# A change to a kernel

A Trainium2 kernel in raw Bass. Each change is traced through the code before it is run; then its result is given, and at the end why.

## The inputs

The reference program's inputs, by name, type and shape:

~~~text
x: float32 [1250, 1024]
src: int32 [20000]
dst: int32 [20000]
L0_gnn_W: float32 [1024, 1024]
L0_gnn_a: float32 [1, 2048]
L0_mix_w_query_left: float32 [1024, 1024]
L0_mix_w_query_right: float32 [1024, 1024]
L0_mix_w_key: float32 [1024, 1024]
L0_mix_w_value: float32 [1024, 1024]
L0_ffn_gate_W: float32 [1024, 8]
L0_ffn_gate_b: float32 [8]
L0_ffn_expert_W: float32 [8, 1024, 1024]
L0_ffn_expert_b: float32 [8, 1024]
~~~

## The kernel

This version passes the check below. Parts that the changes do not touch are left out, as marked.

~~~python
from contextlib import ExitStack
import concourse.bass as bass
from concourse import mybir
def gps_layer(nc, x, src, dst, gnn_W, gnn_a, w_ql, w_qr, w_key, w_value, gate_W, gate_b, expert_W, expert_b, out):
    f32, f32r = mybir.dt.float32, mybir.dt.float32r
    f16, bf16 = mybir.dt.float16, mybir.dt.bfloat16
    i32, i16, u8 = mybir.dt.int32, mybir.dt.int16, mybir.dt.uint8
    ALU, ACT, AX = mybir.AluOpType, mybir.ActivationFunctionType, mybir.AxisListType
    P = 128
    N, D = x.shape
    E = src.shape[0]
    NE = expert_b.shape[0]
    NT = (N + P - 1) // P
    KB = D // P
    HALF = 512
    NH = D // HALF
    MB = HALF // P
    ROWS = [min(P, N - t * P) for t in range(NT)]
    EP = 125
    EC = E // EP
    assert EP * EC == E
    NB = 7
    GSH = 8
    GS = 1 << GSH
    NGR = (N + GS - 1) // GS
    NBK = NGR * NT
    NC = (E + NBK * (P - 1)) // P
    NC = (NC + 15) // 16 * 16
    TB = 2
    NTK = NC // TB
    NEG_SLOPE, GNN_EPS, LN_EPS, GATE_EPS, W_THRES, TOPK = 0.1, 1e-5, 1e-5, 1e-4, 0.1, 2
    NBLK = (TOPK * N + NE * P) // P
    NSLOT = NBLK + 2
    AT_ONCE = 3
    F32_MAX = 3.4028234e38
    QC = []
# ... lines 37 to 39 left out
    QW = max(w for _, w in QC)
    assert sum(w for _, w in QC) == N and N % 2 == 0
    base = (nc.sbuf_base + 31) // 32 * 32
    RING, BIG, ACC, RAW, QT, SMALL = 0, 16384, 36864, 47104, 49152, 52224
    ctx = ExitStack()
    with ctx:
        def at(name, word, shape, dt=f32):
            return nc.alloc_sbuf_tensor_at(name, shape, dt, offset=base + 4 * word)
        small_at = [SMALL]
        def small(name, shape, dt=f32):
            words = 1
            for s in shape[1:]:
                words *= s
            if dt == f16:
                words = (words + 1) // 2
            t = at(name, small_at[0], shape, dt)
            small_at[0] += (words + 7) // 8 * 8
            assert base + 4 * small_at[0] <= nc.sbuf_usable_end
            return t
        def sem(name):
            return ctx.enter_context(nc.semaphore(name))
# ... lines 61 to 67 left out
        UPPER = [sum(KB - i for i in range(m)) * P for m in range(KB)]
        NUP = UPPER[-1] + P
        LOWER = {}
# ... lines 71 to 73 left out
        NLOW = len(LOWER) * P
# ... lines 75 to 84 left out
        A = ACC
# ... lines 86 to 88 left out
        X = A + 6144
        qs = at("qs", X, [P, 3, QW])
        HR = 6
        HOT = X + 1664
# ... lines 93 to 95 left out
        CNT = A + 8960
        cnt = at("cnt", CNT, [P, NGR, NT, GS], i16)
        assert X + 3 * QW <= HOT and X + 3 * HALF <= HOT and HOT + HR * GS // 2 + HR * P // 2 <= CNT and CNT + NBK * GS // 2 <= SMALL
        hs = at("hs", X, [P, 4, HALF])
        tab_i = at("tab_i", X + 2048, [P, NC], i32)
# ... lines 101 to 106 left out
        TAIL = BIG + 2 * KB * N
# ... lines 108 to 110 left out
        off_i = at("off_i", TAIL + GS // 2 + NC, [P, P], i32)
        assert TAIL + GS // 2 + NC + P <= ACC and NC <= 2 * P
        run8 = at("run8", RING + 14336, [P, NBK, EC], u8)
        R1 = RING + 13312
# ... lines 115 to 117 left out
        HB = NT // 2
# ... lines 119 to 123 left out
        col_i = at("col_i", BIG + 17408 + HB * EC + EC, [P, EC], i32)
        assert 17408 + HB * EC + 2 * EC <= 20480
        tri = at("tri", RAW - 1024, [P, P])
        BS = 64
        assert NBK <= BS - NGR
        ends = at("ends", RAW - 896, [P, NGR, NT + 1])
        tot = at("tot", RAW - 832, [P, NBK])
# ... lines 131 to 136 left out
        below = at("below", RAW - 448, [P, 2, NBK])
        assert NBK * EC <= 8000 and ACC + 2 * NUP <= RAW - 1024
        ATT_N = NT * P
        att_at = [(X + 1536, A + 4096, A + 4096 + ATT_N), (RING, RING + ATT_N, RING + 2 * ATT_N)]
        att = [at(f"att{i}", att_at[i][0], [P, NT, P]) for i in range(2)]
        att_hi = [at(f"att_hi{i}", att_at[i][1], [P, NT, P], f32r) for i in range(2)]
        att_lo = [at(f"att_lo{i}", att_at[i][2], [P, NT, P], f32r) for i in range(2)]
        assert A + 4096 + 2 * ATT_N <= X + HALF and X + 1536 + ATT_N <= CNT
        R2 = RING + 3 * ATT_N
        hp = at("hp", R2, [P, 2, D])
# ... lines 147 to 153 left out
        att_part = at("att_part", R3 + KB * NE + 2 * P, [P, NT // 2, P])
        assert NT == 10 and R3 + KB * NE + 2 * P + NT // 2 * P <= BIG
        e_hi = [at("e_hi0", BIG, [P, KB, D], f32r), at("e_hi1", RING, [P, KB, D], f32r)]
        e_lo = [at("e_lo0", BIG + KB * D, [P, KB, D], f32r), at("e_lo1", RING + KB * D, [P, KB, D], f32r)]
        e_raw = [at(f"e_raw{k}", BIG + 2 * KB * D + (k + MB) % KB * D, [P, D]) for k in range(KB)]
        assert BIG + 2 * KB * D + MB * D == A and MB * D == 4096
        EX = BIG + 3 * KB * D
        gx = at("gx", EX, [P, D])
# ... lines 162 to 164 left out
        bias = at("bias", EX + 4 * D, [P, 2, D])
        assert EX + 6 * D <= RAW
        pad_r = at("pad_r", SMALL - HALF, [P, NE, P], f16)
        pad_c = at("pad_c", EX + 3 * D + HALF, [P, NE, NSLOT], f16)
        G = RAW
        def gate(name, shape, dt=f32):
            nonlocal G
            words = 1
            for d in shape[1:]:
                words *= d
            if dt in (f16, bf16):
                words = (words + 1) // 2
            t = at(name, G, shape, dt)
            G += (words + 7) // 8 * 8
            assert G <= SMALL - HALF
            return t
        g_p = gate("g_p", [P, NT, NE])
# ... lines 182 to 207 left out
        YB = G
# ... lines 209 to 217 left out
        row_of = at("row_of", RAW + 2 * NT * NE, [P, NH, NSLOT], i32)
        assert NH * NSLOT <= NT * NE
        ident = small("ident", [P, P])
        ones = small("ones", [P, P])
        stats = small("stats", [P, 2, 6])
        mvx = small("mvx", [P, 2, 2])
# ... lines 224 to 232 left out
        SH = small_at[0]
# ... lines 234 to 260 left out
        ps = ctx.enter_context(nc.psum_tensor("ps", [P, 8, HALF], f32))
        kv_d = nc.dram_tensor("kv_d", (D, D), f32).ap()
        mix_d = nc.dram_tensor("mix_d", (N, D), f32).ap()
        xn2_d = nc.dram_tensor("xn2_d", (N, D), f32).ap()
        h_d = nc.dram_tensor("h_d", (N, D), f32).ap()
        q_d = nc.dram_tensor("q_d", (D, N), f32).ap()
        al_d = nc.dram_tensor("al_d", (NT * P, 1), f32).ap()
        tab_d = nc.dram_tensor("tab_d", (P * NC, 1), i32).ap()
        def half(w, h):
            return w.rearrange("(k p) n -> p k n", p=P)[:, :, h * HALF:(h + 1) * HALF]
        CH = [half(w_value, 0), half(w_key, 0), half(w_key, 1), half(w_value, 1), half(w_key, 0), half(w_key, 1),
              half(gnn_W, 0), half(gnn_W, 1)]
        C_W, C_END = 6, 8
        NQ = 2 * KB
        def q_unit(i):
            return (w_ql, w_qr)[i % 2].rearrange("(k p) n -> p k n", p=P)[:, :, i // 2 * P:(i // 2 + 1) * P]
        UNITS = 4
        owner, first = [], {}
        def phase(name, owners):
            first[name] = len(owner)
            owner.extend(owners)
        G_PIECES = []
# ... lines 283 to 289 left out
        LOW_KEYS = list(LOWER)
        LOW_BANKS = [LOW_KEYS[i:i + 4] for i in range(0, len(LOW_KEYS), 4)]
# ... lines 292 to 296 left out
        XT_ORDER = [6, 7, 0, 1, 2, 3, 4, 5, 8, 9]
        XT_AHEAD = 5
        xt_of, h_of = {}, {}
        def xt_jobs(t):
            xt_of[t] = len(owner)
            owner.extend(["dve"] * 2)
# ... lines 303 to 309 left out
        XT_LAST = xt_of[XT_ORDER[-1]] + 1
# ... lines 311 to 315 left out
        def tr_jobs(t):
            tr_job[t] = len(owner)
            owner.extend(["act"] * 2)
# ... lines 319 to 327 left out
        def gnn_half(t, h):
            return gnn_job[t] + (2 * h if t == NT - 1 else h)
        def gnn_sum(t):
            return gnn_job[t] + (1 if t == NT - 1 else 2)
        def released(n):
            return (s_free_act if owner[n] == "act" else s_free_dve), owner[:n + 1].count(owner[n])
        def h_job(h, t):
            return h_of[t] if h == 0 else first["H1"] + t
        def q_job(i, c):
            return first["Q"] + 3 * i + c
        def mix_job(t, h):
            return first["MIX"] + NH * t + h
# ... lines 340 to 372 left out
        s_gate_used, s_gate, s_gexp = sem("s_gate_used"), sem("s_gate"), sem("s_gexp")
# ... lines 374 to 390 left out
        GNN_END = gnn_job[NT - 1] + 3
        FIRST_LO = 3
        AHEAD = [4] + [5] * (NE - 2)
        MID = (P - 1) / 2
        ROUND = 1.5 * 2 ** 23
        TICK_FIRST = 4
        def tick_slots(j):
            per_job = 2
            return range(min(NTK, per_job * max(0, j - TICK_FIRST)), min(NTK, per_job * max(0, j + 1 - TICK_FIRST)))
        SPLITS = {("T", 0): {0: 1, 1: 1, 4: 1, 5: 1}, ("KV", 0): {0: 2, 1: 1, 2: 1, 4: 2, 5: 1, 6: 1},
                  ("T", 1): {1: 1, 2: 1, 3: 1, 4: 1}, ("KV", 1): {0: 2, 1: 1, 2: 1, 4: 2, 5: 1, 6: 1}}
        LOADS = [2, 0, 1, 1, 2, 0, 1, 1]
        NORMS = [[], [0], [1, 2], [3, 4], [5], [6], [7, 8], [9]]
        def splits(stage, h, m):
            return SPLITS[stage, h].get(m, 0)
        TICK_JOBS = TICK_FIRST + (NTK + 1) // 2
        assert TICK_JOBS <= 3 * NQ + 2 * NH * 2
        @block.sync
        def _(sp):
            def load_unit(u):
                c, r = divmod(u, UNITS)
                if u >= 2:
                    sp.wait_ge(s_wlo, u - 1)
                sp.dma_start(w_raw[:, u % 2], CH[c][:, 2 * r:2 * r + 2, :]).then_inc(s_raw[u % 2], 16)
# ... lines 415 to 421 left out
            def load_x(tiles):
                for t in tiles:
                    sp.dma_start(acc[0:ROWS[t], t, :], x[t * P:t * P + ROWS[t], :]).then_inc(s_x[t], 16)
# ... lines 425 to 428 left out
            for h in range(NH):
                for m in range(KB):
# ... lines 431 to 436 left out
                    if h == 1 and m == 0:
                        load_x(range(3, NT))
                    sp.wait_ge(s_free_dve, released(first[f"KV{h}"] + m)[1])
                    sp.dma_start(kv_d[m * P:(m + 1) * P, h * HALF:(h + 1) * HALF], kv_out[:, m % 4]).then_inc(s_kvs[m % 4], 16)
                if h == 0:
# ... lines 442 to 449 left out
            def load_q(i):
                sp.dma_start(q_in[i % 3][:, :, :], q_unit(i)).then_inc(s_q[i % 3], 16)
# ... lines 452 to 454 left out
            for h in range(NH):
                for t in range(NT):
                    n, w = NT * h + t, ROWS[t]
                    sp.wait_ge(*released(h_job(h, t)))
                    sp.dma_start(h_d[t * P:t * P + w, h * HALF:(h + 1) * HALF], hs[0:w, n % 4, :]).then_inc(s_hst[n % 4], 16)
            sp.wait_ge(s_scat, 16 * EC)
            sp.dma_start(tab_i[:, :], tab_d.rearrange("(p c) o -> p (c o)", c=NC)).then_inc(s_tabr, 16)
            sp.wait_ge(s_alsum, 1)
            sp.dma_start(al_d.rearrange("(t p) o -> p (t o)", p=P), al[:, :], allow_slow_non_contiguous=True).then_inc(s_ald, 16)
            for s in s_kvs:
                sp.wait_ge(s, 16 * 2 * NH)
            def load_tile(t):
                i, w = NQ + t, ROWS[t]
                for c, (lo, n) in enumerate(QC):
                    if lo < t * P + w and t * P < lo + n:
                        sp.wait_ge(s_qs[c], 16 * KB)
                sp.dma_start(q_in[i % 3][:, :, 0:w], q_d.rearrange("(b p) n -> p b n", p=P)[:, :, t * P:t * P + w]).then_inc(s_q[i % 3], 16)
            for i in range(NQ):
                for c, (lo, w) in enumerate(QC):
                    if i % 2 == 1:
                        sp.wait_ge(*released(q_job(i, c)))
                        sp.dma_start(q_d[i // 2 * P:(i // 2 + 1) * P, lo:lo + w], qs[:, c, 0:w]).then_inc(s_qs[c], 16)
                    if i == NQ - 1 and c == 0:
# ... lines 478 to 486 left out
            def load_residual(j):
                t, h = divmod(j, NH)
                if j >= 2:
                    sp.wait_ge(s_ms[j % 2], 16 * (j // 2))
                sp.dma_start(xm[0:ROWS[t], j % 2, :], x[t * P:t * P + ROWS[t], h * HALF:(h + 1) * HALF]).then_inc(s_xr[j % 2], 16)
# ... lines 492 to 503 left out
            for t in range(NT):
# ... lines 505 to 507 left out
                for h in range(NH):
                    sp.wait_ge(*released(mix_job(t, h)))
                    j = NH * t + h
                    sp.dma_start(mix_d[t * P:t * P + ROWS[t], h * HALF:(h + 1) * HALF], xm[0:ROWS[t], j % 2, :]).then_inc(s_ms[j % 2], 16)
# ... lines 512 to 518 left out
            def load_expert(e, rows, running=None):
                for k in rows:
                    if running is not None and k == AT_ONCE:
                        sp.wait_ge(s_gx, first_block[running] * 16 + 32)
                    if e >= 1:
                        sp.wait_ge(s_elo, KB * (e - 1) + k + 1)
                    sp.dma_start(e_raw[k][:, :], expert_W[e, k * P:(k + 1) * P, :]).then_inc(s_er[k], 16)
            def load_bias(e):
                sp.dma_start(bias[:, e % 2, :], expert_b[e:e + 1, :].partition_broadcast(P)).then_inc(s_bias[e % 2], 16)
            def load_target(t):
                sp.wait_ge(s_z, t - 1)
                sp.dma_start(al_bc[:, t % 2, :], al_d[t * P:(t + 1) * P, :].rearrange("p o -> o p").partition_broadcast(P)).then_inc(s_alb[t % 2], 16)
# ... lines 531 to 569 left out
        def _(pool):
            nc.gpsimd.memset(ident[:, :], 0.0).then_inc(s_pool, 1)
            nc.gpsimd.memset(ones[:, :], 1.0).then_inc(s_const, 1)
            pool.wait_ge(s_pool, 1)
            nc.gpsimd.affine_select(out=ident[:, :], in_=ident[:, :], compare_op=ALU.not_equal, fill=1.0,
                                    base=0, pattern=[[-1, P]], channel_multiplier=1).then_inc(s_const, 1)
            nc.gpsimd.iota(rank[:, :], [[-1, NE]], base=NE, channel_multiplier=0,
                           allow_small_or_imprecise_dtypes=True).then_inc(s_const, 1)
            nc.gpsimd.memset(tab_0[:, :], 0).then_inc(s_tz0, 1)
            nc.gpsimd.memset(hexp[:, :], -0.5).then_inc(s_pool, 1)
# ... lines 580 to 590 left out
            nc.gpsimd.iota(chunk_no[:, :], [[P, 2]], base=0, channel_multiplier=1,
                           allow_small_or_imprecise_dtypes=True).then_inc(s_tri, 1)
            pool.wait_ge(s_tz, 16)
            pool.wait_ge(s_pos, 1)
# ... lines 595 to 597 left out
            nc.gpsimd.iota(iota_g[:, :], [[1, GS]], base=1, channel_multiplier=0,
                           allow_small_or_imprecise_dtypes=True).then_inc(s_ig, 1)
            def sum_tiles(t):
                pool.wait_ge(s_att, t + 1)
# ... lines 602 to 627 left out
            nc.gpsimd.iota(tok[:, :], [[P, NT]], base=0, channel_multiplier=1,
                           allow_small_or_imprecise_dtypes=True).then_inc(s_tri2, 1)
            nc.gpsimd.iota(io16[:, :], [[1, P]], base=0, channel_multiplier=0,
                           allow_small_or_imprecise_dtypes=True).then_inc(s_tri2, 1)
            for i in range(2):
                pool.wait_ge(s_xn2d[i], 16 * (NT // 2))
                pool.wait_ge(s_x2s[i], 16 * (NT // 2))
            steps = [0]
            def step(i):
                steps[0] += 1
                i.then_inc(s_step, 1)
                pool.wait_ge(s_step, steps[0])
            G = nc.gpsimd
# ... lines 641 to 648 left out
            def gather_rows(index):
                nc.gpsimd.indirect_dma_start(out=gx[:, :], out_offset=None, in_=xn2_d,
                                             in_offset=bass.IndirectOffsetOnAxis(ap=index, axis=0)).then_inc(s_gx, 16)
# ... lines 652 to 692 left out
        def _(act):
            def split_hi(u):
                c, r = divmod(u, UNITS)
                act.wait_ge(s_raw[u % 2], 16 * (u // 2 + 1))
                if c >= 2 and r == 0 and c in ring_free:
                    act.wait_ge(s_full, ring_free[c])
                nc.scalar.copy(w_hi[c % 2][:, 2 * r:2 * r + 2, :], w_raw[:, u % 2]).then_inc(s_whi, 1)
            def evac(n, dst_ap, rows=P, cols=HALF):
                act.wait_ge(s_full, n + 1)
                i = nc.scalar.copy(dst_ap, ps[0:rows, n % NB, 0:cols])
                if owner[n] == "act":
                    i.then_inc(s_free_act, 1)
                else:
                    i.then_inc(s_hi, 1)
            act.wait_ge(s_const, 1)
            nc.scalar.activation(warm[:, :], ones[:, 0:1], ACT.Sqrt)
            act.wait_ge(s_const, 3)
            for t in range(NT):
# ... lines 711 to 739 left out
            def xt_high(t):
                for g in range(2):
                    w = ROWS[t]
                    n = xt_of[t] + g
                    act.wait_ge(s_full, n + 1)
                    nc.scalar.copy(xt_hi[:, MB * g:MB * g + MB, t * P:t * P + w],
                                   ps[:, n % NB, :].rearrange("p (b c) -> p b c", c=P)[:, :, 0:w]).then_inc(s_hi, 1)
            for t in XT_ORDER[:XT_AHEAD]:
                xt_high(t)
            def q_hi_split(i):
                act.wait_ge(s_q[i % 3], 16 * (i // 3 + 1))
                w = P if i < NQ else ROWS[i - NQ]
                nc.scalar.copy(q_hi[i % 3][:, :, 0:w], q_in[i % 3][:, :, 0:w]).then_inc(s_qhi, 1)
# ... lines 753 to 782 left out
            def h_split(t):
                act.wait_ge(s_x[t], 48)
                nc.scalar.copy(h_hi[0:ROWS[t], t, :], h_in[0:ROWS[t], t, :]).then_inc(s_hhi, 1)
# ... lines 786 to 798 left out
            def nodes_out(i):
                w = ROWS[i]
                act.wait_ge(s_rsum, i + 1)
                if i >= 1:
                    act.wait_ge(s_x2, i)
                for h in range(NH):
                    n = gnn_half(i, h)
                    act.wait_ge(s_full, n + 1)
                    c = slice(h * HALF, (h + 1) * HALF)
                    nc.scalar.activation(hneg[0:w, c], ps[0:w, n % NB, :], ACT.Exp, scale=rsum[0:w, i:i + 1])
                    nc.scalar.activation(hp[0:w, i % 2, c], ps[0:w, n % NB, :], ACT.Copy, bias=1.0,
                                         scale=rsum[0:w, i:i + 1]).then_inc(s_free_act, 1)
            def gate_in(i):
                w = ROWS[i]
                if i >= 2:
                    act.wait_ge(s_gate_used, i - 1)
                for g in range(2):
                    n = tr_job[i] + g
                    act.wait_ge(s_full, n + 1)
                    nc.scalar.copy(xg[:, i % 2, MB * g:MB * g + MB, 0:w],
                                   ps[:, n % NB, :].rearrange("p (b c) -> p b c", c=P)[:, :, 0:w]).then_inc(s_free_act, 1)
# ... lines 820 to 833 left out
            def expert_hi(e, rows):
                for k in rows:
                    act.wait_ge(s_er[k], 16 * (e + 1))
                    nc.scalar.copy(e_hi[e % 2][:, k, :], e_raw[k][:, :]).then_inc(s_ehi, 1)
            def block_hi(i, g):
                act.wait_ge(s_tr, i * 2 + (g + 1))
                nc.scalar.copy(lt_hi[:, MB * g:MB * g + MB, :],
                               ps[:, 4 + g, :].rearrange("p (b c) -> p b c", c=P)).then_inc(s_lhi, 1)
# ... lines 842 to 879 left out
        def _(dve):
            chained = [0]
            def link(i):
                chained[0] += 1
                i.then_inc(s_chain, 1)
                dve.wait_ge(s_chain, chained[0])
            def split_lo(u):
                c, r = divmod(u, UNITS)
                dve.wait_ge(s_whi, u + 1)
                nc.vector.tensor_tensor(w_lo[c % 2][:, 2 * r:2 * r + 2, :], w_raw[:, u % 2],
                                        w_hi[c % 2][:, 2 * r:2 * r + 2, :].bitcast(f32), ALU.subtract).then_inc(s_wlo, 1)
            hi_count = [0]
            def evac_lo(n, dst_ap, src_ap, hi_ap):
                hi_count[0] += 1
                dve.wait_ge(s_hi, hi_count[0])
                nc.vector.tensor_tensor(dst_ap, src_ap, hi_ap.bitcast(f32), ALU.subtract).then_inc(s_free_dve, 1)
            def norm_stats(t):
                w, v = ROWS[t], mvx[0:ROWS[t], t % 2, :]
                dve.wait_ge(s_x[t], 16)
                for g in range(2):
                    i = nc.vector.bn_stats(stats[0:w, g, :], acc[0:w, t, g * HALF:(g + 1) * HALF])
                link(i)
                link(nc.vector.bn_aggr(v, stats[0:w, :, :].rearrange("p a b -> p (a b)")))
                nc.vector.tensor_copy(mean[0:w, t:t + 1], v[:, 0:1])
                nc.vector.tensor_scalar(v[:, 1:2], v[:, 1:2], LN_EPS, None, ALU.add).then_inc(s_var, 1)
                dve.wait_ge(s_var, t + 1)
            def normalise(t):
                w = ROWS[t]
                dve.wait_ge(s_sd, t + 1)
                link(nc.vector.reciprocal(nt2[0:w, :], sdx[0:w, t % 2:t % 2 + 1]))
                link(nc.vector.scalar_tensor_tensor(nt1[0:w, :], nt2[0:w, :], nt2[0:w, :], mvx[0:w, t % 2, 1:2], ALU.mult, ALU.mult))
                link(nc.vector.tensor_scalar(nt1[0:w, :], nt1[0:w, :], -0.5, 1.5, ALU.mult, ALU.add))
                link(nc.vector.tensor_tensor(rstd[0:w, t:t + 1], nt1[0:w, :], nt2[0:w, :], ALU.mult))
                nc.vector.tensor_scalar(acc[0:w, t, :], acc[0:w, t, :], mean[0:w, t:t + 1], rstd[0:w, t:t + 1],
                                        ALU.subtract, ALU.mult).then_inc(s_xn, 1)
# ... lines 915 to 930 left out
            V = nc.vector
            def gram_lo(i):
                m, lo, w = G_PIECES[i]
                off, n = UPPER[m] + lo - m * P, first["G"] + i
                evac_lo(n, gu_lo[:, off:off + w], ps[:, n % NB, 0:w], gu_hi[:, off:off + w])
            e_ = slice(0, EP)
            def scan_group(g):
                b = slice(g * NT, (g + 1) * NT)
                dve.wait_ge(s_in, g + 1)
                flat = in8[e_, b, :].rearrange("p a b -> p (a b)")
                V.tensor_tensor_scan(run8[e_, b, :].rearrange("p a b -> p (a b)"), flat, flat, 0.0, ALU.add, ALU.max)
# ... lines 942 to 980 left out
            def edge_places(v):
                b = slice(v * HB, (v + 1) * HB)
                o = place_sum if v == 0 else place
                if v == 1:
                    dve.wait_ge(s_tz, 16)
                link(V.tensor_tensor(o[e_, :, :], run8[e_, b, :], place0[e_, b].unsqueeze(2).to_broadcast([EP, HB, EC]), ALU.add))
                link(V.tensor_tensor(o[e_, :, :], o[e_, :, :], in8[e_, b, :], ALU.mult))
                if v >= 1:
                    link(V.tensor_tensor(place_sum[e_, :, :], place_sum[e_, :, :], place[e_, :, :], ALU.add))
            def edge_addresses():
                V.tensor_scalar(src_i[e_, :], src_i[e_, :], GS - 1, None, ALU.bitwise_and)
                link(V.tensor_scalar(dst_i[e_, :], dst_i[e_, :], P - 1, None, ALU.bitwise_and))
                link(V.scalar_tensor_tensor(val_i[e_, :], src_i[e_, :], float(P), dst_i[e_, :], ALU.mult, ALU.add))
                V.tensor_scalar(val_i[e_, :], val_i[e_, :], 1.0, None, ALU.add)
                link(V.tensor_reduce(pos_f[e_, :], place_sum[e_, :, :].rearrange("p a b -> p b a"), AX.X, ALU.add))
                link(V.tensor_copy(col_i[e_, :], pos_f[e_, :]))
                V.tensor_scalar(addr_i[e_, :], col_i[e_, :], P - 1, None, ALU.bitwise_and)
                link(V.tensor_scalar(col_i[e_, :], col_i[e_, :], P.bit_length() - 1, None, ALU.logical_shift_right))
                V.scalar_tensor_tensor(addr_i[e_, :], addr_i[e_, :], float(NC), col_i[e_, :], ALU.mult, ALU.add).then_inc(s_pos, 1)
                dve.wait_ge(s_pos, 1)
# ... lines 1001 to 1030 left out
            def xt_low(t):
                for g in range(2):
                    w = ROWS[t]
                    n = xt_of[t] + g
                    if t == XT_ORDER[0] and g == 1:
                        for b in range(4):
                            dve.wait_ge(s_kvs[b], 16 * 2 * NH)
                    evac_lo(n, xt_lo[:, MB * g:MB * g + MB, t * P:t * P + w],
                            ps[:, n % NB, :].rearrange("p (b c) -> p b c", c=P)[:, :, 0:w],
                            xt_hi[:, MB * g:MB * g + MB, t * P:t * P + w])
# ... lines 1041 to 1044 left out
            def q_lo_split(i):
                dve.wait_ge(s_qhi, i + 1)
                w = P if i < NQ else ROWS[i - NQ]
                V.tensor_tensor(q_lo[i % 3][:, :, 0:w], q_in[i % 3][:, :, 0:w], q_hi[i % 3][:, :, 0:w].bitcast(f32),
                                ALU.subtract).then_inc(s_qlo, 1)
# ... lines 1050 to 1052 left out
            for h in range(NH):
                for t in range(NT):
                    w, n = ROWS[t], NT * h + t
                    c = slice(h * HALF, (h + 1) * HALF)
                    dve.wait_ge(*released(h_job(h, t)))
                    link(V.tensor_tensor_reduce(out=a_junk[0:w, :], in0=hs[0:w, n % 4, :], in1=a_bc[0:w, c], scale=1.0,
                                                scalar=0.0, op0=ALU.mult, op1=ALU.add, accum_out=al2[0:w, h, t:t + 1]))
# ... lines 1060 to 1080 left out
            REGS = 8
            offset = {}
            def hot(b, j):
                q = TB * b + j
                s = q % HR
                if j == 0 and b >= HR // TB:
                    dve.wait_ge(s_counted, b - HR // TB + 1)
                if q == 0:
                    dve.wait_ge(s_ig, 1)
                    for x in s_hst:
                        dve.wait_ge(x, 16 * (NH * NT // 4))
                V.tensor_scalar(hot_s[:, s, :], iota_g[:, :], s_tab[:, q:q + 1], None, ALU.is_equal)
                V.tensor_scalar(hot_d[:, s, :], iota_g[:, 0:P], d_tab[:, q:q + 1], None, ALU.is_equal).then_inc(s_hot, 1)
# ... lines 1094 to 1110 left out
            def ticks_start(j):
                before, after = tick_slots(j - 1), tick_slots(j + 1)
                for x in range(TB):
                    if len(before) > 1:
                        add(before[1], x)
                    if len(after) > 0:
                        hot(after[0], x)
            def ticks_middle(j):
                now, after = tick_slots(j), tick_slots(j + 1)
                for x in range(TB):
                    if len(after) > 1:
                        hot(after[1], x)
                    if len(now) > 0:
                        add(now[0], x)
            def q_product(j):
                i, c = divmod(j, 3)
                if i % 2 == 1:
                    n, w = q_job(i, c), QC[c][1]
                    dve.wait_ge(s_full, n + 1)
                    dve.wait_ge(s_free_act, released(q_job(i - 1, c))[1])
                    V.tensor_tensor(qs[:, c, 0:w], ps[:, n % NB, 0:w], qs[:, c, 0:w], ALU.mult).then_inc(s_free_dve, 1)
            for i in range(NQ):
# ... lines 1133 to 1148 left out
            def scores(t):
                z = att[t % 2][:, :, :]
                dve.wait_ge(s_alb[t % 2], 16 * (t // 2 + 1))
                if t == 1:
                    dve.wait_ge(s_full, first["GNN"])
                if t >= 2:
                    dve.wait_ge(s_atthi, t - 1)
                    dve.wait_ge(s_attlo, t - 1)
                    dve.wait_ge(s_sum, t - 1)
                link(nc.vector.tensor_tensor(z, al_bc[:, t % 2, :].unsqueeze(1).to_broadcast([P, NT, P]),
                                             ar[:, :].unsqueeze(2).to_broadcast([P, NT, P]), ALU.add))
                nc.vector.scalar_tensor_tensor(z, z, NEG_SLOPE, z, ALU.mult, ALU.max).then_inc(s_z, 1)
            def weights(t):
                w, z = ROWS[t], att[t % 2][:, :, :]
                dve.wait_ge(s_e, t + 1)
                if t == 0:
                    dve.wait_ge(s_cadd, NC)
                g, c = divmod(t * P, GS)
                nc.vector.scalar_tensor_tensor(z[:, :, 0:w], z[:, :, 0:w], F32_MAX, cnt[:, g, :, c:c + w],
                                               ALU.min, ALU.mult).then_inc(s_att, 1)
            def att_split(t):
                dve.wait_ge(s_atthi, t + 1)
                nc.vector.tensor_tensor(att_lo[t % 2][:, :, :], att[t % 2][:, :, :], att_hi[t % 2][:, :, :].bitcast(f32),
                                        ALU.subtract).then_inc(s_attlo, 1)
            def h_split(t):
                dve.wait_ge(s_hhi, t + 1)
                nc.vector.tensor_tensor(h_lo[0:ROWS[t], t, :], h_in[0:ROWS[t], t, :], h_hi[0:ROWS[t], t, :].bitcast(f32),
                                        ALU.subtract).then_inc(s_hlo, 1)
            def mix_add(j):
                t, h = divmod(j, NH)
                w, n = ROWS[t], mix_job(t, h)
                dve.wait_ge(s_xr[j % 2], 16 * (j // 2 + 1))
                dve.wait_ge(s_full, n + 1)
                nc.vector.tensor_tensor(xm[0:w, j % 2, :], ps[0:w, n % NB, :], xm[0:w, j % 2, :], ALU.add).then_inc(s_free_dve, 1)
# ... lines 1183 to 1202 left out
            for t in range(NT + 2):
                if 1 <= t < NT:
                    att_split(t)
                if 2 <= t < NT + 2:
                    i = t - 2
                    w = ROWS[i]
                    n = gnn_sum(i)
                    dve.wait_ge(s_full, n + 1)
                    rs = rsum[0:w, i:i + 1]
                    nc.vector.tensor_scalar(rs, ps[0:w, n % NB, 0:1], GNN_EPS, None, ALU.add).then_inc(s_free_dve, 1)
                    dve.wait_ge(s_free_dve, released(n)[1])
                    nc.vector.reciprocal(rs, rs).then_inc(s_rsum, 1)
                if t + 1 < NT:
                    scores(t + 1)
                if 2 <= t < NT + 2:
                    pieces = [(NH - 1, slice(0, D))] if i < NT - 1 else [(h, slice(h * HALF, (h + 1) * HALF)) for h in range(NH)]
                    x2v = x_in[0:w, i % 2, :]
                    for h, c in pieces:
                        hv = hp[0:w, i % 2, c]
                        dve.wait_ge(s_free_act, released(gnn_half(i, h))[1])
                        link(nc.vector.scalar_tensor_tensor(hv, hneg[0:w, c], 1.0, hv, ALU.min, ALU.max))
                        dve.wait_ge(s_mx[i % 2], 16 * (i // 2 + 1))
# ... lines 1225 to 1250 left out
            def expert_lo(e, rows):
                for k in rows:
                    dve.wait_ge(s_ehi, KB * e + k + 1)
                    V.tensor_tensor(e_lo[e % 2][:, k, :], e_raw[k][:, :], e_hi[e % 2][:, k, :].bitcast(f32),
                                    ALU.subtract).then_inc(s_elo, 1)
# ... lines 1256 to 1265 left out
            def over_experts(v):
                return v.unsqueeze(2).to_broadcast([P, NT, NE])
            def over_tiles(v):
                return v.unsqueeze(1).to_broadcast([P, NT, NE])
            def over_ends(v):
                return v.unsqueeze(2).to_broadcast([P, NE, NT])
            S = sc[:, :, :]
# ... lines 1273 to 1277 left out
            def choose(pick, scores, top):
                link(V.tensor_tensor(g_key[:, :, :], scores, over_experts(top), ALU.is_ge))
                link(V.tensor_tensor(g_key[:, :, :], g_key[:, :, :], over_tiles(rank[:, :]), ALU.mult))
                link(V.tensor_reduce(g_t[:, :], g_key[:, :, :], AX.X, ALU.max))
                link(V.tensor_tensor(pick, g_key[:, :, :], over_experts(g_t[:, :]), ALU.is_equal))
# ... lines 1283 to 1311 left out
            def token_rows(c):
                return V.tensor_tensor(tok_r[:, c * NT:(c + 1) * NT, :], io_mid[:, :].unsqueeze(1).to_broadcast([P, NT, P]),
                                       p_lo[:, c, :].unsqueeze(2).to_broadcast([P, NT, P]), ALU.is_equal)
# ... lines 1315 to 1330 left out
            def block_lo(i, g):
                dve.wait_ge(s_lhi, i * 2 + (g + 1))
                V.tensor_tensor(lt_lo[:, MB * g:MB * g + MB, :], ps[:, 4 + g, :].rearrange("p (b c) -> p b c", c=P),
                                lt_hi[:, MB * g:MB * g + MB, :].bitcast(f32), ALU.subtract).then_inc(s_llo, 1)
# ... lines 1335 to 1362 left out
            for e in range(NE):
# ... lines 1364 to 1370 left out
                        dve.wait_ge(s_sum2, i * 2 + (1 + h))
                        dve.wait_ge(s_mm, i * 3 + (1 + 2 * h))
                        V.tensor_tensor(yb[:, c], ps[:, h, :], bias[:, e % 2, c], ALU.add).then_inc(s_ye, 1)
                        block_lo(i + 1, h)
                if e + 1 < NE:
                    expert_lo(e + 1, range(AHEAD[e], KB))
        @block.tensor
        def _(pe):
            def bank_free(n):
                if n >= NB:
                    pe.wait_ge(*released(n - NB))
            def chunk_ready(c):
                pe.wait_ge(s_wlo, UNITS * (c + 1))
            def three(o, lh, ll, rh, rl, k, last_k):
                nc.tensor.matmul(o, lh, rh, start=(k == 0), stop=False)
                nc.tensor.matmul(o, lh, rl, start=False, stop=False)
                return nc.tensor.matmul(o, ll, rh, start=False, stop=(k == last_k))
            def gram_piece(i, t):
                m, lo, w = G_PIECES[i]
                r = ROWS[t]
                a, b = (v[0:r, t, m * P:(m + 1) * P] for v in (xn_hi, xn_lo))
                c, d = (v[0:r, t, lo:lo + w] for v in (xn_hi, xn_lo))
                last = three(ps[:, i % NB, 0:w], a, b, c, d, t, NT - 1)
                if t == NT - 1:
                    last.then_inc(s_full, 1)
            for t in range(NT):
                pe.wait_ge(s_xlo, t + 1)
                for i in range(NB):
                    gram_piece(i, t)
            for i in range(NB, len(G_PIECES)):
                bank_free(i)
                for t in range(NT):
                    gram_piece(i, t)
            def bucket_totals():
                pe.wait_ge(s_tot, 1)
                nc.tensor.matmul(ps[:, 7, 0:NBK], tri[0:EP, :], tot[0:EP, :], start=True, stop=True)
                nc.tensor.matmul(ps[:, 7, NBK:2 * NBK], ones[0:EP, :], tot[0:EP, :], start=True, stop=True).then_inc(s_totp, 1)
            pe.wait_ge(s_const, 3)
            for i, keys in enumerate(LOW_BANKS):
                for part, (g, n) in enumerate(((gu_hi, first["LOW"] + 2 * i), (gu_lo, first["LOW"] + 2 * i + 1))):
                    bank_free(n)
                    if i == 0:
                        pe.wait_ge(s_free_dve, released(first["G"] + len(G_PIECES) - 1)[1])
                    if i == len(LOW_BANKS) - 1 and part == 0:
                        bucket_totals()
                    for j, (row, col) in enumerate(keys):
                        off = UPPER[col] + (row - col) * P
                        last = nc.tensor.transpose(ps[:, n % NB, j * P:(j + 1) * P], g[:, off:off + P].bitcast(f32), ident[:, :])
                    last.then_inc(s_full, 1)
            def bucket_offsets():
                pe.wait_ge(s_off, 1)
                nc.tensor.transpose(ps[0:2, 7, 0:P], off_f[:, :], ident[:, :]).then_inc(s_offp, 1)
            def gram(k, m, part):
                if k <= m:
                    off = UPPER[k] + (m - k) * P
                    return (gu_hi, gu_lo)[part][:, off:off + P]
                off = LOWER[(k, m)]
                return (gl_hi, gl_lo)[part][:, off:off + P]
            for h in range(NH):
                c = 3 * h
                chunk_ready(c)
                if h == 0:
                    pe.wait_ge(*released(first["T0"] - 1))
                    pe.wait_ge(*released(first["T0"] - 2))
                for m in range(KB):
                    n = first[f"T{h}"] + m
                    bank_free(n)
                    for k in range(KB):
                        last = three(ps[:, n % NB, :], gram(k, m, 0), gram(k, m, 1), w_hi[c % 2][:, k, :], w_lo[c % 2][:, k, :], k, KB - 1)
                    last.then_inc(s_full, 1)
                    if h == 0 and m == KB - 1:
                        bucket_offsets()
                for m in range(KB):
                    c = 3 * h + 1 + m // MB
                    if m % MB == 0:
                        chunk_ready(c)
                    n = first[f"KV{h}"] + m
                    bank_free(n)
                    col = (m % MB) * P
                    for k in range(KB):
                        if m == 0:
                            pe.wait_ge(*released(first[f"T{h}"] + k))
                        last = three(ps[:, n % NB, :], w_hi[c % 2][:, k, col:col + P], w_lo[c % 2][:, k, col:col + P],
                                     t_hi[:, k, :], t_lo[:, k, :], k, KB - 1)
                    last.then_inc(s_full, 1)
            def transposes(n, tile, g, w):
                for b in range(MB):
                    last = nc.tensor.transpose(ps[:, n % NB, b * P:b * P + w], tile[0:w, (MB * g + b) * P:(MB * g + b + 1) * P],
                                               ident[0:w, 0:w])
                last.then_inc(s_full, 1)
            def x_transposes(t):
                pe.wait_ge(s_xn2, t + 1)
                for g in range(2):
                    n = xt_of[t] + g
                    bank_free(n)
                    transposes(n, acc[:, t, :], g, ROWS[t])
            def nodes_times(h, t):
                c, n, w = C_W + h, h_job(h, t), ROWS[t]
                bank_free(n)
                if h == 0:
                    pe.wait_ge(*released(xt_of[t] + 1))
                for k in range(KB):
                    if t == 0 and k % 2 == 0:
                        pe.wait_ge(s_wlo, UNITS * c + k // 2 + 1)
                    last = three(ps[0:w, n % NB, :], xt_hi[:, k, t * P:t * P + w], xt_lo[:, k, t * P:t * P + w],
                                 w_hi[c % 2][:, k, :], w_lo[c % 2][:, k, :], k, KB - 1)
                last.then_inc(s_full, 1)
            for t in XT_ORDER[:XT_AHEAD]:
                x_transposes(t)
            for h in range(NH):
                for t in range(NT):
                    nodes_times(h, t)
                    if h == 0 and XT_AHEAD + t < NT:
                        x_transposes(XT_ORDER[XT_AHEAD + t])
            def tick(b):
                pe.wait_ge(s_hot, TB * (b + 1))
                if b == 0:
                    pe.wait_ge(s_offi, 1)
                else:
                    pe.wait_ge(s_cadd, TB * b)
                for j in range(TB):
                    s = (TB * b + j) % HR
                    last = nc.tensor.matmul(ps[:, 7, j * GS:(j + 1) * GS], hot_d[:, s, :], hot_s[:, s, :], start=True, stop=True)
                last.then_inc(s_counted, 1)
            for i in range(NQ):
                pe.wait_ge(s_qlo, i + 1)
                for c, (lo, w) in enumerate(QC):
                    n = q_job(i, c)
                    bank_free(n)
                    now = tick_slots(3 * i + c)
                    for k in range(KB):
                        last = three(ps[:, n % NB, 0:w], q_hi[i % 3][:, k, :], q_lo[i % 3][:, k, :],
                                     xt_hi[:, k, lo:lo + w], xt_lo[:, k, lo:lo + w], k, KB - 1)
                        if k == MB - 1 and len(now) > 0:
                            tick(now[0])
                    last.then_inc(s_full, 1)
                    if len(now) > 1:
                        tick(now[1])
            pe.wait_ge(s_kvlo, 2 * UNITS)
            for t in range(NT):
                w, i = ROWS[t], NQ + t
                pe.wait_ge(s_qlo, i + 1)
                for h in range(NH):
                    n = mix_job(t, h)
                    bank_free(n)
                    now = tick_slots(3 * NQ + NH * t + h)
                    for k in range(KB):
                        last = three(ps[0:w, n % NB, :], q_hi[i % 3][:, k, 0:w], q_lo[i % 3][:, k, 0:w],
                                     w_hi[h][:, k, :], w_lo[h][:, k, :], k, KB - 1)
                        if k == MB - 1 and len(now) > 0:
                            tick(now[0])
                    last.then_inc(s_full, 1)
                    if len(now) > 1:
                        tick(now[1])
            def gate(i):
                w = ROWS[i]
                if i == 0:
                    pe.wait_ge(s_gw, 32)
                    pe.wait_ge(s_cadd, NC)
                pe.wait_ge(*released(tr_job[i] + 1))
                for k in range(KB):
                    last = nc.tensor.matmul(ps[0:w, 7, i * NE:(i + 1) * NE], xg[:, i % 2, k, 0:w], gw[:, k, :],
                                            start=(k == 0), stop=(k == KB - 1))
                last.then_inc(s_gate_used, 1)
            def rows_transposed(i):
                pe.wait_ge(s_xn2, NT + i + 1)
                for g in range(2):
                    n = tr_job[i] + g
                    bank_free(n)
                    transposes(n, xn2[:, i % 2, :], g, ROWS[i])
            def nodes_half(t, h):
                w, n = ROWS[t], gnn_half(t, h)
                bank_free(n)
                for d in range(NT):
                    r = ROWS[d]
                    last = three(ps[0:w, n % NB, :], att_hi[t % 2][0:r, d, 0:w], att_lo[t % 2][0:r, d, 0:w],
                                 h_hi[0:r, d, h * HALF:(h + 1) * HALF], h_lo[0:r, d, h * HALF:(h + 1) * HALF], d, NT - 1)
                last.then_inc(s_full, 1)
            def weight_sums(t):
                w, n = ROWS[t], gnn_sum(t)
                bank_free(n)
                pe.wait_ge(s_sum, t + 1)
                nc.tensor.matmul(ps[0:w, n % NB, 0:2], att_sum[:, t % 2, 0:w], ones[:, 0:2], start=True, stop=True).then_inc(s_full, 1)
            for t in range(NT):
                if t == NT - 1:
                    rows_transposed(NT - 3)
                pe.wait_ge(s_attlo, t + 1)
                if t == 0:
                    pe.wait_ge(s_hlo, NT)
                if t < NT - 1:
                    for h in range(NH):
                        nodes_half(t, h)
                    weight_sums(t)
                    if t >= 3:
                        gate(t - 3)
                    if t >= 2:
                        rows_transposed(t - 2)
            nodes_half(NT - 1, 0)
            weight_sums(NT - 1)
            nodes_half(NT - 1, 1)
            rows_transposed(NT - 2)
            gate(NT - 4)
            gate(NT - 3)
            gate(NT - 2)
            rows_transposed(NT - 1)
            gate(NT - 1)
            pe.wait_ge(s_gtot, 1)
            nc.tensor.matmul(ps[:, 7, 0:NE], tri2[:, :], g_tot[:, :], start=True, stop=True)
            nc.tensor.matmul(ps[:, 7, NE:2 * NE], ones[:, :], g_tot[:, :], start=True, stop=True).then_inc(s_gtotp, 1)
            pe.wait_ge(s_bounds, 1)
            first_block = [pe.value_load(bounds[0:1, e:e + 1], min_val=0, max_val=NBLK) for e in range(NE + 1)]
            for c in range(2):
                pe.wait_ge(s_toks, c + 1)
                for t in range(NT):
                    last = nc.tensor.matmul(ps[:, 2, 0:NSLOT], tok_r[:, c * NT + t, :], tok_c[:, c * NT + t, :],
                                            start=(t + c == 0), stop=(t == NT - 1 and c == 1))
            last.then_inc(s_tokp, 1)
            pe.wait_ge(s_non, 1)
            nc.tensor.matmul(ps[:, 6, 0:NE], tri2[:, :], pad_n[:, :], start=True, stop=True).then_inc(s_nonp, 1)
            def block_transposes(g):
                for b in range(MB):
                    k = MB * g + b
                    last = nc.tensor.transpose(ps[:, 4 + g, b * P:(b + 1) * P], gx[:, k * P:(k + 1) * P], ident[:, :])
                last.then_inc(s_tr, 1)
            pe.wait_ge(s_gx, 16)
            for g in range(2):
                block_transposes(g)
            pe.wait_ge(s_wtab, 1)
            for c in range(2 * NT):
                last = nc.tensor.matmul(ps[:, 7, 0:3 * NSLOT], tok_r[:, c, :], tok_w[:, c, :, :].rearrange("p a b -> p (a b)"),
                                        start=(c == 0), stop=(c == 2 * NT - 1))
            last.then_inc(s_wsum, 1)
            pe.wait_ge(s_pad, 1)
            for e in range(NE):
                last = nc.tensor.matmul(ps[:, 6, 64:64 + NSLOT], pad_r[:, e, :], pad_c[:, e, :], start=(e == 0), stop=(e == NE - 1))
            last.then_inc(s_padp, 1)
            for e in range(NE):
                with pe.Fori(first_block[e], first_block[e + 1]) as i:
                    for h in range(NH):
                        c = slice(h * HALF, (h + 1) * HALF)
                        pe.wait_ge(s_ye, i * 2 + (1 + h))
                        for k in range(KB):
                            if h == 0 and k % MB == 0:
                                pe.wait_ge(s_llo, i * 2 + (k // MB + 1))
                            if h == 0:
                                pe.wait_ge(s_elo, KB * e + k + 1)
                            last = three(ps[:, h, :], lt_hi[:, k, :], lt_lo[:, k, :], e_hi[e % 2][:, k, c], e_lo[e % 2][:, k, c],
                                         k, KB - 1)
                            if k == KB - 1 or (h == 1 and k == MB - 1):
                                last.then_inc(s_mm, 1)
                        if h == 0:
                            pe.wait_ge(s_gx, i * 16 + 32)
                            pe.wait_ge(s_llo, i * 2 + 2)
                            for b in range(2):
                                block_transposes(b)
_INS = ["x", "src", "dst", "L0_gnn_W", "L0_gnn_a", "L0_mix_w_query_left", "L0_mix_w_query_right", "L0_mix_w_key",
        "L0_mix_w_value", "L0_ffn_gate_W", "L0_ffn_gate_b", "L0_ffn_expert_W", "L0_ffn_expert_b"]
def kernel(**inputs):
    import numpy as np
    import concourse.bacc as bacc
    from concourse.bass_utils import run_bass_kernel_spmd
    nc = bacc.Bacc("TRN2", target_bir_lowering=False, num_devices=1)
    arrays, args = {}, []
    for name in _INS:
        a = np.ascontiguousarray(inputs[name])
        arrays["in_" + name] = a
        args.append(nc.dram_tensor("in_" + name, a.shape, mybir.dt.from_np(a.dtype), kind="ExternalInput").ap())
    y = nc.dram_tensor("out_0", inputs["x"].shape, mybir.dt.float32, kind="ExternalOutput").ap()
    gps_layer(nc, *args, y)
    r = run_bass_kernel_spmd(nc, [arrays], core_ids=[0])
    return r.results[0]["out_0"]
~~~

## The check

Each version is built for the chip and then run in the instruction-level simulator with its race detector on. The run must end, and the outputs must be finite and agree with the reference within bounds. A version can fail by a data race, a semaphore race, a deadlock, NaN or inf, wrong values, a read of memory that it has not written, or a refusal by the build. The simulator fills memory that was never written with NaN and refuses most reads of bytes that still belong to an earlier tile.

## Change 1, to the kernel above

~~~diff
--- before.py
+++ after.py
@@ -1568,23 +1568,33 @@
             nodes_half(NT - 1, 0)
             weight_sums(NT - 1)
             nodes_half(NT - 1, 1)
+            SPARE = gnn_sum(NT - 1) % NB
+            assert SPARE in (0, 1, 3)
+            pe.wait_ge(*released(gnn_sum(NT - 1)))
+            def keep_busy(times):
+                for _ in range(times):
+                    nc.tensor.matmul(ps[:, SPARE, 0:P], ident[:, :], ones[:, :], start=True, stop=True)
             rows_transposed(NT - 2)
-            gate(NT - 4)
-            gate(NT - 3)
-            gate(NT - 2)
+            keep_busy(2)
+            for i in range(NT - 4, NT - 1):
+                gate(i)
+                keep_busy(2)
             rows_transposed(NT - 1)
             gate(NT - 1)
+            keep_busy(14)
             pe.wait_ge(s_gtot, 1)
             nc.tensor.matmul(ps[:, 7, 0:NE], tri2[:, :], g_tot[:, :], start=True, stop=True)
             nc.tensor.matmul(ps[:, 7, NE:2 * NE], ones[:, :], g_tot[:, :], start=True, stop=True).then_inc(s_gtotp, 1)
             pe.wait_ge(s_bounds, 1)
             first_block = [pe.value_load(bounds[0:1, e:e + 1], min_val=0, max_val=NBLK) for e in range(NE + 1)]
+            keep_busy(14)
             for c in range(2):
                 pe.wait_ge(s_toks, c + 1)
                 for t in range(NT):
                     last = nc.tensor.matmul(ps[:, 2, 0:NSLOT], tok_r[:, c * NT + t, :], tok_c[:, c * NT + t, :],
                                             start=(t + c == 0), stop=(t == NT - 1 and c == 1))
             last.then_inc(s_tokp, 1)
+            keep_busy(18)
             pe.wait_ge(s_non, 1)
             nc.tensor.matmul(ps[:, 6, 0:NE], tri2[:, :], pad_n[:, :], start=True, stop=True).then_inc(s_nonp, 1)
             def block_transposes(g):
~~~

### Trace

**Step 1. The diff.**
- Hunk a: after `nodes_half(NT - 1, 1)` it sets `SPARE = gnn_sum(NT - 1) % NB`, asserts it is 0, 1 or 3, and adds `pe.wait_ge(*released(gnn_sum(NT - 1)))`.
- Hunk b: `keep_busy(times)` issues matmuls into `ps[:, SPARE, 0:P]` from `ident` and `ones`, with start and stop set and no semaphore increment.
- Hunk c: the calls `gate(NT-4)`, `gate(NT-3)`, `gate(NT-2)` become a loop, with `keep_busy(2)` before it and after each gate.
- Hunk d: `keep_busy(14)` comes after `gate(NT - 1)`, 14 more after the `value_load`s, and 18 after the increment of `s_tokp`.

**Step 2. Which bank is SPARE?** The printed parts give a count if D is 1024 (`HALF` 512, `KB` 8, `MB` 4). NT is 10 by an assert.
- Gram pieces of at most 512 columns: two each for m=0..3 and one each for m=4..7, so 12. The list itself is left out.
- LOW: 28 blocks in 7 banks, two parts, so 14, total 26.
- T0, KV0, T1, KV1: 32, total 58.
- XT 20 and H 20, total 98. Q 3*16, total 146. MIX 20, total 166.
- GNN: nine tiles of three jobs before tile 9 make 27. PE order puts tr(0..7) before it, 16 jobs. `gnn_job[9]` = 209.

Then half 0 is job 209, the sum is 210 and half 1 is 211 (`gnn_half` adds 2*h for the last tile). 210 % 7 = 0, so SPARE is 0 and the assert holds. The phase lines are partly unseen, but the assert also restricts any other count.

**Step 3. Do later numbered jobs use bank 0?** `rows_transposed(8)` takes jobs 212 and 213, banks 2 and 3. `rows_transposed(9)` takes 214 and 215, banks 4 and 5. Half 1 is in bank 1 and half 0 in bank 6. Relative to the sum's job these are offsets 2 to 5, 1 and -1, so none meets SPARE modulo 7 whatever the absolute count. ACT may still be reading banks 6 and 1 in `nodes_out(9)` while the filler runs, but those are other banks.

**Step 4. Is bank 0 free when the filler begins?** Job 210 is read by DVE: `tensor_scalar(rs, ps[0:w, n % NB, 0:1], ...).then_inc(s_free_dve, 1)`. This is its only PSUM read; the reciprocal works on `rs`. `released(210)` counts the "dve" owners up to and including 210, so the new wait passes only when that read has completed. The previous user, job 203, was covered by `bank_free(210)` in `weight_sums`. A DVE read and a PE write in bank 0 therefore cannot overlap. The wait is needed, since no earlier wait covers job 210, and it stands before the first `keep_busy`.

**Step 5. Can the new wait close a cycle?** The increment comes at DVE's t = 11, i = 9. It waits for `s_full` 211, which `weight_sums(9)` gives before the new wait. Before it DVE must finish t = 10, i = 8.
- `rs` of 8 needs `gnn_sum(8)`, issued in the PE loop at t = 8.
- The pieces of 8 need `released(gnn_half(8, h))`, which needs ACT `nodes_out(8)`. That waits for `s_rsum` 9 and `s_x2` 8, both DVE work already passed.
- ACT might place `gate_in(7)` in front. It needs `s_gate_used` 6, gates 0..5. The loop runs `gate(t-3)` for t = 3..8, gates 0..5, so 6 is reached. It also needs tr(7), issued as `rows_transposed(NT - 3)` at t = 9, before the wait.
- `gate_in(8)` needs 7 gates and tr(8), both after the new wait. Could DVE's tile 8 depend on it? tr(8) itself waits for `s_xn2` 19, the normalised tile 8 from DVE's t = 10, so a passing order cannot have tile 8 waiting for it.
- Reuse of `xn2[:, 8 % 2]` needs tr(6), issued at t = 8.

Lines 1225 to 1250 and 820 to 833 are left out. In the passing order `rows_transposed(8)` already needs DVE's i = 8 work, and the next DVE step for i = 9 is the `rs` instruction: at t = 11 no `att_split` or `scores` runs. The new wait asks for one short step more. No cycle appears.

**Step 6. Semaphore side.** `s_free_dve` is incremented by DVE and its value only rises. Later increments cannot pass the threshold early, because the count reaches `released(210)` only with that instruction. The filler increments nothing, so `s_full`, `s_gate_used`, `s_gtotp` and `s_tokp` keep their values.

**Step 7. Accumulation groups.** A start matmul clears the written-bits of the whole bank on the 32-partition quadrants it writes, here all of bank 0. Which groups are open?
- `gate(i)` works in bank 7 and runs k = 0..7 to its stop before each `keep_busy(2)`.
- The token group in bank 2 spans c = 0, 1 and t = 0..9. One filler call comes before it, the other after `last.then_inc(s_tokp, 1)`.
- The totals, in bank 7 columns 0..2*NE, are single matmuls, with the filler outside the pair.

In each case the filler touches another bank and stands outside the group. `last` is also safe, because `keep_busy` does not assign it.

**Step 8. Filler against the expert loop.** Experts write `ps[:, h, :]`, banks 0 and 1, with `start=(k == 0)`. The last filler is `keep_busy(18)`, before `s_non`. By the Trainium skill's TensorE page, MATMULs start and complete in program order, so the first expert matmul lands after them. Its start flag discards filler values and bits over all 512 columns. DVE reads `ps[:, h, :]` only after `s_mm`, which expert matmuls raise. The full-array filler uses one row tile, so the row-tile collision does not arise either.

**Step 9. Other users of bank 0 during the routing phase?** The printed PE code in this span writes banks 7, 2, 6, 4 and 5. A reader needs something written there; nothing printed writes bank 0 for routing. Left-out DVE lines are not guessed at.

**Step 10. Operands.** `ident` and `ones` are fp32 [128,128] tiles from `small`, which advances its offset, so the two do not alias. Pool wrote both under `s_const`; PE waited `s_const` 3 long before. `ones` is read again for the totals and `ident` to the end for the transposes. K = 128, M = 128, N = 128 fp32 is 512 bytes in one bank, legal for TensorE. After the totals, `ones` is read by 32 more fillers. No printed line writes it again, and `pad_r`, at `SMALL - HALF`, spans NE*64 words, ending at SMALL for NE up to 8.

**Step 11. The rewritten loop and names.** `range(6, 9)` gives gates 6, 7, 8 in the old order. tr(8) precedes gate(8), and tr(9) precedes gate(9). `gate_in(9)` needs 8 gates, 0..7, all issued before `rows_transposed(9)`. `i` is rebound later by `Fori`, so the leftover value is harmless. `keep_busy` is defined before its first call.

**Step 12. Weighing.** The riskiest new access is the first filler write to bank 0, beside DVE's read of the row sums; `pe.wait_ge(*released(gnn_sum(NT - 1)))` closes it. The second risk, a cycle through that wait, is closed by DVE's order up to `rs` of tile 9. What remains is an unseen use of `ones` or of bank 0. The forecast is that the version will pass.

Verdict before the run: it passes the check (chance of passing: 91 in 100).

### Result

The version passed the check. It also gave the right result on a Trainium2 chip.

## Why change 1 passed

A near version failed with a data race:

~~~text
PsumBankConflict: PSUM bank conflict (core 0): DVE READ(ps) and the earlier PE WRITE(ps) both use PSUM bank 7, partitions 0-31, and nothing orders them: the earlier instruction is PE instruction #4374 and engine DVE is only synchronized with PE instructions through #4365.
Prior Instruction I-12226 :  PE Matmult out=[dt.float32@ps_set+3968:[[4096, 128], [1, 128]]] in=[dt.float32@ones_185_set:[[128, 128], [1, 128]], dt.float32@ident_184_set:[[128, 128], [1, 128]]] start_tensor_calc=True stop_tensor_calc=True tile_size=(128, 128) tile_position=(0, 0) 
[cut]
~~~

From that version to this one:

~~~diff
--- before.py
+++ after.py
@@ -1569,7 +1569,10 @@
             weight_sums(NT - 1)
             nodes_half(NT - 1, 1)
+            SPARE = gnn_sum(NT - 1) % NB
+            assert SPARE in (0, 1, 3)
+            pe.wait_ge(*released(gnn_sum(NT - 1)))
             def keep_busy(times):
                 for _ in range(times):
-                    nc.tensor.matmul(ps[:, 7, HALF - P:HALF], ident[:, :], ones[:, :], start=True, stop=True)
+                    nc.tensor.matmul(ps[:, SPARE, 0:P], ident[:, :], ones[:, :], start=True, stop=True)
             rows_transposed(NT - 2)
             keep_busy(2)
~~~

The easiest break is a filler matmul writing a bank that another engine is still reading. Here `SPARE` is 210 % 7 = 0, the bank of the last row sum. DVE reads it in `tensor_scalar(rs, ps[0:w, n % NB, 0:1], ...).then_inc(s_free_dve, 1)`, and `pe.wait_ge(*released(gnn_sum(NT - 1)))` holds PE until that read has completed. After that, the printed code touches bank 0 again only in the expert matmuls. These follow in PE order, begin with `start=(k == 0)`, and are read only after `s_mm`.

The near version wrote `ps[:, 7, HALF - P:HALF]`. Its message gives offset 3968 = 7*512 + 384, which is that slice, against a DVE read of bank 7. PE #4374 lies nine instructions past #4365, the last one DVE is synchronised with. The DVE access is likely the read of the gate scores, with the filler one of the 14 after `gate(NT - 1)`; the message names no DVE line. Separate columns did not help. The deciding rule, in both the message and the skill's PSUM page, is that two engines in one bank and quadrant must be ordered. Moving the filler to bank 0 removes the clash in bank 7, and the new wait covers the row-sum read. The version without that wait was not run.

The trace in hindsight. The forecast was right. Step 4 decided it, with step 2's bank count and steps 3, 8 and 9 on other users of bank 0. Recounted: 12 + 14 + 32 + 40 + 48 + 20 = 166, then 27 + 16 gives 209, so the sum is job 210 in bank 0. The 32 later fillers are 14 + 18. Step 2 rested partly on left-out phase lines, step 5 on lines 820 to 833 and 1225 to 1250, and steps 9 and 10 on unseen users of bank 0 and `ones`. The pass settles in the simulator that the new wait closes no cycle and that no unseen access conflicts; the chip run separately gave the right result.

To carry over. When filler matmuls with no semaphore are added, list every ScalarE or VectorE access to the target bank, by bank rather than by column, and find the wait that puts each earlier access before the first filler, and for each later access a wait on an increment that PE issues after the last filler.
